# A change to a kernel

A Trainium2 kernel in raw Bass. Each change is traced through the code before it is run; then its result is given, and at the end why.

## The inputs

From the reference program:

~~~python
kernel_name = 'mk_perceiver_d2_seqx_r4_7ed8b7'
~~~

The reference program's inputs, by name, type and shape:

~~~text
x: float32 [16, 64, 256]
ctx_768: float32 [16, 1601, 192]
mask_BxS_bf1: bool [16, 64]
mask_BxS2_bf1: bool [16, 1601]
L0_xattn_Wq: float32 [256, 256]
L0_xattn_bq: float32 [256]
L0_xattn_Wk: float32 [192, 256]
L0_xattn_bk: float32 [256]
L0_xattn_Wv: float32 [192, 256]
L0_xattn_bv: float32 [256]
L0_xattn_Wo: float32 [256, 256]
L0_xattn_bo: float32 [256]
L0_attn_Wh: float32 [256, 256]
L0_attn_bh: float32 [256]
L0_attn_Wq: float32 [256, 256]
L0_attn_bq: float32 [256]
L0_attn_Wk: float32 [256, 256]
L0_attn_bk: float32 [256]
L0_attn_Wv: float32 [256, 256]
L0_attn_bv: float32 [256]
L0_attn_beta: float32 [256]
L0_attn_ln_w: float32 [256]
L0_attn_ln_b: float32 [256]
L0_attn_Wo: float32 [256, 256]
L0_attn_bo: float32 [256]
L0_ffn_gate_w: float32 [16, 256]
L0_ffn_w_gate: float32 [16, 256, 128]
L0_ffn_w_up: float32 [16, 256, 128]
L0_ffn_w_down: float32 [16, 128, 256]
L0_ffn_ws_gate: float32 [256, 128]
L0_ffn_ws_up: float32 [256, 128]
L0_ffn_ws_down: float32 [128, 256]
L1_xattn_Wq: float32 [256, 128]
L1_xattn_Wk: float32 [192, 128]
L1_xattn_Wv: float32 [192, 256]
L1_xattn_W_film_in: float32 [256, 512]
L1_xattn_b_film_in: float32 [512]
L1_xattn_W_film_out: float32 [256, 512]
L1_xattn_b_film_out: float32 [512]
L1_xattn_g_norm_in: float32 [256]
L1_xattn_b_norm_in: float32 [256]
L1_xattn_g_norm_out: float32 [256]
L1_xattn_b_norm_out: float32 [256]
L1_xattn_g_ffn: float32 [256]
L1_xattn_b_ffn: float32 [256]
L1_xattn_W1: float32 [256, 1024]
L1_xattn_b1: float32 [1024]
L1_xattn_W2: float32 [1024, 256]
L1_xattn_b2: float32 [256]
L1_xattn_log_dt: float32 [256]
L1_xattn_A_re: float32 [256, 64]
L1_xattn_A_im: float32 [256, 64]
L1_xattn_C_re: float32 [256, 64]
L1_xattn_C_im: float32 [256, 64]
L1_xattn_D_skip: float32 [256]
L1_xattn_mod_gate: float32 []
L1_attn_q_w: float32 [256, 256]
L1_attn_k_w: float32 [256, 256]
L1_attn_v_w: float32 [256, 256]
L1_attn_w1: float32 [32, 256]
L1_attn_w2: float32 [1024, 32]
L1_attn_conv_w: float32 [1024, 3]
L1_attn_bt_w: float32 [32, 256]
L1_attn_bt_b: float32 [32]
L1_attn_o_w: float32 [256, 512]
L1_attn_omega: float32 [1, 1, 1, 2]
L1_attn_phi: float32 [1, 1, 1, 2]
L1_ffn_gate_w: float32 [256, 8]
L1_ffn_w1: float32 [8, 256, 1024]
L1_ffn_w2: float32 [8, 1024, 256]
~~~

## The kernel

This version passes the check below. Parts that the changes do not touch are left out, as marked.

~~~python
from contextlib import ExitStack
import concourse.bass as bass
from concourse import mybir
ALU = mybir.AluOpType
ACT = mybir.ActivationFunctionType
AX = mybir.AxisListType
F32 = mybir.dt.float32
U32 = mybir.dt.uint32
U8 = mybir.dt.uint8
ds = bass.ds
P = 128
B, T, D = 16, 64, 256
TILES = B * T // P
KD = D // P
C, CH = 192, 96
NK = 1601
KC = -(-NK // P)
KLAST = NK - (KC - 1) * P
# ... lines 19 to 23 left out
def first_then_loop(eng, count):
    yield 0
    with eng.Fori(1, count) as i:
        yield i
class Core:
    def __init__(self, nc, ctx, ins):
        self.nc, self.ctx, self.ins = nc, ctx, ins
# ... lines 31 to 35 left out
        self.ones = ctx.enter_context(nc.sbuf_tensor("ones_row", [1, P], F32))
        self.zero = ctx.enter_context(nc.sbuf_tensor("zero_column", [P, 1], F32))
        self.psum = ctx.enter_context(nc.psum_tensor("psum", [P, 8, 512], F32))
        self.made = self.sem("start_constants")
        self.flat = self.psum[:, :, :].rearrange("p b n -> p (b n)")
    def plain(self, eng, *waits):
        for sem, value in waits:
            eng.wait_ge(sem, value)
        self.carried = (self.carried + 1) % 4
        eng.memset(self.carrier[:, self.carried:self.carried + 1], 0.0)
    def sem(self, name):
        return self.ctx.enter_context(self.nc.semaphore(name))
    def stage(self, build):
        with ExitStack() as stack:
            taken = []
            def sem(name):
                taken.append(stack.enter_context(self.nc.semaphore(name)))
                return taken[-1]
# ... lines 54 to 56 left out
            with self.nc.Block() as block:
                @block.gpsimd
                def _(pool):
                    first = 0
                    for n in range(1, len(numbers) + 1):
                        if n == len(numbers) or numbers[n] != numbers[n - 1] + 1:
                            pool.sem_clear(range(numbers[first], numbers[n - 1] + 1))
                            first = n
class Chain:
    def __init__(self, sem, eng, base=0):
        self.sem, self.eng, self.base, self.n = sem, eng, base, 0
    def step(self, ins):
        ins.then_inc(self.sem, 1)
        self.n += 1
# ... lines 71 to 77 left out
class LayerNorm:
    def __init__(self, core, stack, name, transposed=True, source=None, affine=None):
        self.core, self.name = core, name
        self.source, self.affine = source or core.x, affine
        nc = core.nc
        sb = lambda n, s: stack.enter_context(nc.sbuf_tensor(f"{name}_ln_{n}", s, F32))
# ... lines 84 to 110 left out
    def tensor(self, pe):
        for g in range(TILES // 2):
            pe.wait_ge(self.xn_ready, 2 * g + 2)
            for k in range(KD):
                for u in range(2):
                    last = self.core.nc.tensor.transpose(
# ... lines 117 to 119 left out
    def scalar(self, act):
# ... lines 121 to 125 left out
        for g in range(TILES // 2):
            act.wait_ge(self.turned, g + 1)
            if self.affine:
                gain, bias, loaded, count = self.affine
                act.wait_ge(loaded, count)
                for k in range(KD):
                    a.activation(self.xnT[:, k, 2 * g * P:(2 * g + 2) * P],
                                 self.core.psum[:, g, k * 2 * P:(k + 1) * 2 * P], ACT.Identity,
                                 bias=bias[:, k:k + 1], scale=gain[:, k:k + 1]).then_inc(self.xnT_ready, 1)
# ... lines 135 to 163 left out
def cross_attention(core):
    nc, ins, ps, flat = core.nc, core.ins, core.psum, core.flat
    DH, PAIRS = 16, 8
    with ExitStack() as stack:
        sb = lambda n, s: stack.enter_context(nc.sbuf_tensor(f"xa_{n}", s, F32))
        sem = lambda n: core.sem(f"xa_{n}")
# ... lines 170 to 177 left out
        ctxT = sb("ctxT", [CH, 2, 2, NK])
# ... lines 179 to 182 left out
        nmax2, nmax = sb("nmax2", [P, 2]), sb("nmax", [P, 2])
# ... lines 184 to 189 left out
        ctx_loaded = [sem(f"ctx_loaded{i}") for i in range(2)]
# ... lines 191 to 195 left out
        t_ps, t_act, t_dve = sem("probs_turned"), sem("probT_by_act"), sem("probT_by_dve")
# ... lines 197 to 200 left out
        TCOL = 4 * 512
# ... lines 202 to 220 left out
        def _(pe):
# ... lines 222 to 249 left out
            def scores(n, u):
                r = 32 * (u % 4)
                for s, (a, z) in enumerate(SPLITS):
                    if s == 0:
                        pe.wait_ge(e_lo, n)
                    if s == 2:
                        pe.wait_ge(e_hi, n)
                    mm = nc.tensor.matmul(flat[:, a:z], qbd[r:r + 32, u // 4, :, :], kT[r:r + 32, u // 4, a:z],
                                          start=True, stop=True)
                    if s % 2:
                        mm.then_inc(s_lo if s == 1 else s_hi, 1)
# ... lines 261 to 311 left out
        def _(act):
            ln.scalar(act)
            act.wait_ge(bias_scaled, 1)
            for n in range(2):
                for m in range(KD):
                    act.wait_ge(q_ps, 2 * n + m + 1)
                    nc.scalar.activation(qT[:, m, n * 512:(n + 1) * 512], ps[:, QPS + 2 * n + m, :], ACT.Identity,
                                         bias=bq[:, m:m + 1], scale=DH ** -0.5).then_inc(q_sb, 1)
# ... lines 320 to 323 left out
            for i in first_then_loop(act, TILES):
                for h in range(2):
                    nb = 2 * i + h
                    for m in range(2):
                        for n, (a, z) in enumerate(SPLITS):
                            act.wait_ge(k_ps, 8 * nb + 4 * m + n + 1)
                            nc.scalar.activation(kT[:, m, a:z], flat[:, a:z], ACT.Identity,
                                                 bias=bk[:, m:m + 1]).then_inc(k_sb, 1)
                    for u in range(PAIRS):
# ... lines 333 to 336 left out
                        nc.scalar.activation(prob[:, u % 2, 0:KLO], flat[:, 0:KLO], ACT.Exp,
                                             bias=nmax[:, u % 2:u % 2 + 1], accum_out=psums[:, u, 0:1]).then_inc(e_lo, 1)
                        nc.scalar.activation(prob[:, u % 2, KLO:NK], flat[:, KLO:NK], ACT.Exp,
                                             bias=nmax[:, u % 2:u % 2 + 1], accum_out=psums[:, u, 1:2]).then_inc(e_hi, 1)
            turned(PAIRS * B - 1)
        @block.vector
        def _(dve):
# ... lines 344 to 356 left out
            def scale(n, u):
# ... lines 358 to 364 left out
            def maximum(n, u):
                dve.wait_ge(s_lo, n + 1)
                nc.vector.tensor_reduce(nmax2[:, 0:1], flat[:, 0:KLO], AX.X, ALU.max, negate=True).then_inc(max_step, 1)
                dve.wait_ge(s_hi, n + 1)
                nc.vector.tensor_reduce(nmax2[:, 1:2], flat[:, KLO:NK], AX.X, ALU.max, negate=True).then_inc(max_step, 1)
                dve.wait_ge(max_step, 2 * n + 2)
                nc.vector.tensor_tensor(nmax[:, u % 2:u % 2 + 1], nmax2[:, 0:1], nmax2[:, 1:2], ALU.min).then_inc(max_ready, 1)
            def outputs(nb, h):
                dve.wait_ge(pv_done, PAIRS * nb + 8)
# ... lines 374 to 385 left out
            for i in first_then_loop(dve, TILES):
                for h in range(2):
                    nb = 2 * i + h
                    first_batch = isinstance(nb, int) and nb == 0
                    if not first_batch:
                        scale(PAIRS * nb - 1, 7)
                        dve.wait_ge(s_hi, PAIRS * nb)
# ... lines 393 to 401 left out
                    for g in range(7):
# ... lines 403 to 406 left out
                        else:
                            nc.vector.tensor_copy(v[0:KLAST, 12, :], ps[0:KLAST, 4, 0:D]).then_inc(v_sb, 1)
# ... lines 409 to 417 left out
def linear_attention(core):
    nc, ins, ps = core.nc, core.ins, core.psum
    PAIRS = TILES // 2
    with ExitStack() as stack:
        sb = lambda n, s: stack.enter_context(nc.sbuf_tensor(f"la_{n}", s, F32))
        sem = lambda n: core.sem(f"la_{n}")
# ... lines 424 to 427 left out
        gain, bias = sb("gain", [P, D]), sb("bias", [P, D])
# ... lines 429 to 442 left out
        step, var_ready, std_ready, gated = sem("vector_step"), sem("var_ready"), sem("std_ready"), sem("gated")
# ... lines 444 to 448 left out
        def _(sp):
# ... lines 450 to 453 left out
            sp.dma_start(bias[:], ins["la_bias"].broadcast_to([P, D])).then_inc(w_loaded, 16)
        @block.gpsimd
        def _(pool):
            nc.gpsimd.memset(v1[:, :, :, 1, :], 1.0).then_inc(ones_made, 1)
            pool.wait_ge(ln.xnT_ready, TILES // 2)
            for i in first_then_loop(pool, PAIRS):
                pool.wait_ge(h_ps, 2 * i)
                pool.wait_ge(q_ps, i)
                nc.gpsimd.tensor_copy(xt[:], ln.xnT[:, :, ds(i * 2 * P, 2 * P)]).then_inc(xt_ready, 1)
        @block.tensor
        def _(pe):
# ... lines 465 to 468 left out
            for i in first_then_loop(pe, PAIRS):
# ... lines 470 to 476 left out
                for u in range(2):
# ... lines 478 to 480 left out
                    nc.tensor.matmul(ps[:, 1 + 2 * u, :], core.ones[:], bkv[:], start=False, stop=True).then_inc(kv_ps, 1)
                for u in range(2):
# ... lines 483 to 486 left out
                    nc.tensor.matmul(ps[:, 2 + 2 * u, 0:D], core.ones[:], beta[:], start=False, stop=True).then_inc(h_ps, 1)
# ... lines 488 to 520 left out
        def _(act):
# ... lines 522 to 524 left out
            for i in first_then_loop(act, PAIRS):
                act.wait_ge(q_ps, i + 1)
                for m in range(KD):
                    nc.scalar.activation(qT[:, m, :], ps[:, 0, m * D:(m + 1) * D], ACT.Sigmoid,
                                         bias=bq[:, m:m + 1]).then_inc(q_sb, 1)
                for u in range(2):
                    act.wait_ge(kv_ps, 2 * i + u + 1)
                    nc.scalar.activation(k[:, u, :], ps[:, 1 + 2 * u, 0:D], ACT.Sigmoid, bias=core.zero[:]).then_inc(k_sb, 1)
                    nc.scalar.activation(v1[:, u, :, 0, :], ps[:, 1 + 2 * u, D:2 * D].rearrange("p (a b) -> p a b", a=KD),
                                         ACT.Copy).then_inc(v_sb, 1)
                act.wait_ge(var_ready, i + 1)
                nc.scalar.activation(std[:], std[:], ACT.Sqrt, bias=core.zero[:]).then_inc(std_ready, 1)
                act.wait_ge(turned, i + 1)
                nc.scalar.activation(gT[:].rearrange("p a b c -> p (a b c)"), ps[:, 5, :], ACT.Copy).then_inc(gT_ready, 1)
        @block.vector
        def _(dve):
# ... lines 541 to 544 left out
            mask = blocks[:].unsqueeze(1).unsqueeze(3).broadcast_to([P, 4, P // 16, 16])
            for i in first_then_loop(dve, PAIRS):
# ... lines 547 to 565 left out
                for u in range(2):
                    nc.vector.tensor_scalar(attn[:, u, :, :], attn[:, u, :, :], mv[:, u, 0:1], std[:, u:u + 1],
                                            ALU.subtract, ALU.mult).then_inc(affine, 1)
# ... lines 569 to 573 left out
                nc.vector.tensor_tensor(a2, a2, wide(bias), ALU.add).then_inc(affine, 1)
# ... lines 575 to 581 left out
def experts_top2(core):
    nc, ins, ps = core.nc, core.ins, core.psum
    E, M, SCALE = 16, 128, 2.5
    with ExitStack() as stack:
        sb = lambda n, s, t=F32: stack.enter_context(nc.sbuf_tensor(f"m2_{n}", s, t))
        sem = lambda n: core.sem(f"m2_{n}")
# ... lines 588 to 591 left out
        scores = sb("scores", [P, TILES, E])
        top, at = sb("top", [P, TILES, 8]), sb("at", [P, TILES, 8], U32)
# ... lines 594 to 597 left out
        part = sb("part", [P, 2, TILES, E])
# ... lines 599 to 602 left out
        r_ps, r_sb, step, made = sem("router_in_psum"), sem("scores_ready"), sem("route_step"), sem("index_made")
        gu_ps, silu_sb, hid_sb, y_ps, x_done = sem("gate_up_in_psum"), sem("silu_ready"), sem("hidden_ready"), sem("y_in_psum"), sem("x_done")
        block = stack.enter_context(nc.Block())
        def load(sp, e, slot):
            sp.dma_start(wgu[:, slot], ins["m2_gate_up"][ds(e, 1)].rearrange("a p k g m -> p (a k) g m")
                         ).then_inc(e_loaded[slot], 16)
            sp.dma_start(wd[:, slot, :], ins["m2_down"][ds(e, 1)].rearrange("a m n -> m (a n)")).then_inc(e_loaded[slot], 16)
# ... lines 610 to 630 left out
        def _(pe):
# ... lines 632 to 640 left out
            def turn(j, slot, loads):
                pe.wait_ge(e_loaded[slot], 32 * loads)
# ... lines 643 to 662 left out
        def _(act):
            ln.scalar(act)
            act.wait_ge(r_ps, 1)
            nc.scalar.activation(scores[:].rearrange("p a b -> p (a b)"), ps[:, 4, 0:TILES * E], ACT.Sigmoid,
                                 bias=core.zero[:]).then_inc(r_sb, 1)
            def turn(j):
                for n in range(2):
                    act.wait_ge(gu_ps, 2 * j + n + 1)
                    act.wait_ge(hid_sb, 2 * j)
                    nc.scalar.activation(silu[:, n, :], ps[:, 2 * n, :], ACT.Silu, bias=core.zero[:]).then_inc(silu_sb, 1)
            turn(0)
            for i in first_then_loop(act, E // 2):
# ... lines 675 to 677 left out
        def _(dve):
# ... lines 679 to 681 left out
            v, c = nc.vector, Chain(step, dve)
            for t in range(TILES):
                c.step(v.max(top[:, t, :], scores[:, t, :]))
            c.wait()
            for t in range(TILES):
                c.step(v.max_index(at[:, t, :], top[:, t, :], scores[:, t, :]))
            c.step(v.tensor_tensor(tsum[:], top[:, :, 0], top[:, :, 1], ALU.add))
            c.wait()
            c.step(v.tensor_copy(atf[:], at[:]))
            c.link(v.tensor_scalar(tsum[:], tsum[:], 1e-20, None, ALU.add))
            c.link(v.reciprocal(tsum[:], tsum[:]))
            c.link(v.scalar_tensor_tensor(weight[:], top[:, :, 0:2], SCALE, tsum[:].unsqueeze(2).broadcast_to([P, TILES, 2]),
                                          ALU.mult, ALU.mult))
            for t in range(TILES):
                for r in range(2):
                    c.step(v.tensor_scalar(part[:, r, t, :], index[:], atf[:, t, r:r + 1], weight[:, t, r:r + 1],
                                           ALU.is_equal, ALU.mult))
            c.wait()
            c.link(v.tensor_tensor(route[:, 0:E, :].rearrange("p e t -> p t e"), part[:, 0], part[:, 1], ALU.add))
            def turn(j, slot, e):
# ... lines 702 to 705 left out
                for g in range(4):
                    dve.wait_ge(y_ps, 4 * j + g + 1)
                    for t in (2 * g, 2 * g + 1):
                        w = route[:, ds(e, 1), t] if not isinstance(e, int) else route[:, e:e + 1, t]
                        last = v.scalar_tensor_tensor(core.x[:, t, :], ps[:, 4 + g, (t % 2) * D:(t % 2 + 1) * D],
                                                      w, core.x[:, t, :], ALU.mult, ALU.add)
                    last.then_inc(x_done, 1)
            turn(0, 0, E)
            for i in first_then_loop(dve, E // 2):
                turn(2 * i + 1, 1, 2 * i)
                turn(2 * i + 2, 0, 2 * i + 1)
class Filter:
# ... lines 718 to 722 left out
    def __init__(self, core):
        nc = core.nc
        self.core = core
        keep = lambda n, s: core.ctx.enter_context(nc.sbuf_tensor(f"filter_{n}", s, F32))
# ... lines 727 to 731 left out
    def factors(self, core):
        nc, ins, N = core.nc, core.ins, self.N
        NA = KD * N
        with ExitStack() as stack:
# ... lines 736 to 742 left out
            loaded, counted, step = core.sem("filter_loaded"), core.sem("filter_pos"), core.sem("filter_step")
# ... lines 744 to 757 left out
            def _(act):
                act.wait_ge(loaded, 8 * 16)
                nc.scalar.activation(dt[:], dt[:], ACT.Exp, bias=core.zero[:]).then_inc(dt_ready, 1)
                act.wait_ge(args_ready, 1)
                nc.scalar.activation(grow[:], grow[:], ACT.Exp, bias=core.zero[:]).then_inc(waves, 1)
                nc.scalar.activation(sine[:], angle[:], ACT.Sin, bias=core.zero[:]).then_inc(waves, 1)
                nc.scalar.activation(cosine[:], cosarg[:], ACT.Sin, bias=core.zero[:]).then_inc(waves, 1)
            @block.vector
            def _(dve):
                v, c = nc.vector, Chain(step, dve)
# ... lines 768 to 771 left out
                for k in range(KD):
                    c.step(v.tensor_scalar(grow[:, k * N:(k + 1) * N], a_re[:, k, :], dt[:, k:k + 1], None, ALU.mult))
                    c.step(v.tensor_scalar(angle[:, k * N:(k + 1) * N], a_im[:, k, :], dt[:, k:k + 1], None, ALU.mult))
                c.link(v.tensor_scalar(angle[:, NA:], pos[:], omega[:, 0:1], phi[:, 0:1], ALU.mult, ALU.add))
                c.link(v.tensor_scalar(turns[:], angle[:], self.INV_TURN, self.MAGIC, ALU.mult, ALU.add))
                c.link(v.tensor_scalar(turns[:], turns[:], self.MAGIC, None, ALU.subtract))
                for part in self.TURN:
                    c.link(v.scalar_tensor_tensor(angle[:], turns[:], -part, angle[:], ALU.mult, ALU.add))
# ... lines 780 to 790 left out
                c.step(v.tensor_copy(self.rotary[:, 0, :], cosine[:, NA:]))
                c.step(v.tensor_copy(self.rotary[:, 1, :], sine[:, NA:]))
# ... lines 793 to 798 left out
                tt(t2[:], t2[:], nr[:], ALU.subtract)
# ... lines 800 to 803 left out
                tt(self.gr[:], self.gr[:], m[:], ALU.subtract)
# ... lines 805 to 807 left out
                c.step(v.tensor_scalar(self.gr[:], self.gr[:], 2.0, None, ALU.mult))
                c.link(v.tensor_scalar(self.gi[:], self.gi[:], 2.0, None, ALU.mult))
    def powers(self, core, stack, pool):
        nc, N, L = core.nc, self.N, self.L
        sb = lambda n, s: stack.enter_context(nc.sbuf_tensor(f"powers_{n}", s, F32))
# ... lines 813 to 817 left out
        for k in range(KD):
            zr, zi = self.zr[:, k, :], self.zi[:, k, :]
            c.step(nc.gpsimd.tensor_copy(wr[:, 0, :], self.gr[:, k, :]))
            c.link(nc.gpsimd.tensor_copy(wi[:, 0, :], self.gi[:, k, :]))
            s = 1
            while s < L:
# ... lines 824 to 827 left out
                tt(wr[:, s:2 * s, :], a, b, ALU.subtract)
                if 2 * s < L:
                    tt(a, wr[:, 0:s, :], wide(zi), ALU.mult)
                    tt(b, wi[:, 0:s, :], wide(zr), ALU.mult)
                    tt(wi[:, s:2 * s, :], a, b, ALU.add)
                    tt(s1[:], zr, zi, ALU.mult)
                    tt(zr, zr, zr, ALU.mult)
                    tt(zi, zi, zi, ALU.mult)
                    tt(zr, zr, zi, ALU.subtract)
                    tt(zi, s1[:], s1[:], ALU.add)
                s *= 2
            m = N // 2
            while m:
                tt(wr[:, :, 0:m], wr[:, :, 0:m], wr[:, :, m:2 * m], ALU.add)
                m //= 2
            c.link(nc.gpsimd.tensor_copy(self.kernel[:, k, :], wr[:, :, 0]))
            tt(self.kernel[:, k, 0:1], self.kernel[:, k, 0:1], self.skip[:, k:k + 1], ALU.add)
def topk_attention(core, xn, cT, ln):
    nc, ins, ps, flat = core.nc, core.ins, core.psum, core.flat
    H, DH, PAIRS, TOP = 4, 32, 2, 32
    MASKED, TAKEN = 1e30, -3e38
    with ExitStack() as stack:
        sb = lambda n, s, t=F32: stack.enter_context(nc.sbuf_tensor(f"tk_{n}", s, t))
        sem = lambda n: core.sem(f"tk_{n}")
# ... lines 852 to 860 stand in the diff
        top, etop = sb("top", [P, 2, TOP]), sb("exp_top", [P, TOP])
        nmax, total, scale = sb("nmax", [P, 2]), sb("total", [P, 2]), sb("scale", [P, 2])
        minus1, inverted = sb("minus1", [P, 1]), sem("total_inverted")
        tmt, tmt_ready = sb("tile_token_mask", [P, 2]), sem("tile_token_mask")
        part = sb("cT_by_pair", [CH, PAIRS, 2, TILES * P])
        fold = sb("fold", [P, T])
        cs = sb("cs", [P, C])
# ... lines 868 to 873 stand in the diff
        TCOL = 4 * 512
# ... lines 875 to 880 stand in the diff
            sp.dma_start(wq[:], ins["tk_wq"]).then_inc(w_loaded, 16)
# ... lines 882 to 903 stand in the diff
            nc.gpsimd.tensor_tensor(fold[:], core.ident[:, 0:T], core.ident[:, T:P], ALU.add).then_inc(fold_ready, 1)
            pool.wait_ge(tm_ready, 1)
# ... lines 906 to 929 stand in the diff
            pe.wait_ge(w_loaded, 4 * 16)
            for n in range(2):
                pe.wait_ge(ln.xnT_ready, 2 * n + 2)
                for k in range(KD):
                    mm = nc.tensor.matmul(ps[:, 4 + n, :], wq[:, k, :], ln.xnT[:, k, n * 512:(n + 1) * 512],
                                          start=(k == 0), stop=(k == KD - 1))
                mm.then_inc(q_ps, 1)
            g = 0
            for n in range(2):
                pe.wait_ge(q_sb, n + 1)
                for h in range(H):
                    for c in range(2):
                        if g >= 4:
                            pe.wait_ge(qw_sb, g - 3)
                        nc.tensor.matmul(ps[0:CH, g % 4, :], wkT[DH * h:DH * h + DH, c * CH:(c + 1) * CH],
                                         qT[DH * h:DH * h + DH, n * 512:(n + 1) * 512], start=True, stop=True).then_inc(qw_ps, 1)
# ... lines 946 to 962 stand in the diff
                for c in (KC - 1, *range(KC - 1)):
                    mm = nc.tensor.transpose(flat[0:width(c), TCOL + c * P:TCOL + (c + 1) * P],
                                             e_all[:, c * P:c * P + width(c)], core.ident[:])
# ... lines 966 to 971 stand in the diff
                mm.then_inc(c_ps, 1)
                pe.wait_ge(cs_ready, n + 1)
                for c in range(2):
                    mm = nc.tensor.matmul(ps[0:CH, 4, c * T:(c + 1) * T], cs[:, c * CH:(c + 1) * CH], fold[:],
                                          start=True, stop=True)
# ... lines 977 to 990 stand in the diff
            for n in range(2):
                act.wait_ge(q_ps, n + 1)
                nc.scalar.activation(qT[:, n * 512:(n + 1) * 512], ps[:, 4 + n, :], ACT.Copy,
                                     scale=DH ** -0.5).then_inc(q_sb, 1)
            g = 0
            for n in range(2):
                for h in range(H):
                    for c in range(2):
# ... lines 999 to 1045 stand in the diff
            for i in first_then_loop(dve, TILES):
# ... lines 1047 to 1053 stand in the diff
                        c.step(nc.vector.max(best, src))
                        c.wait_plain(core)
                        c.step(nc.vector.match_replace(left[:, u % 2, :], best, src, TAKEN))
                        c.wait_plain(core)
                    nc.vector.tensor_scalar(nmax[:, u % 2:u % 2 + 1], top[:, u % 2, 0:1], -1.0, None,
                                            ALU.mult).then_inc(picked, 1)
                    assert c.n == STEPS
            dve.wait_ge(f_sb, 4 * TILES)
            nc.vector.tensor_tensor(cT[:], part[:, 0], part[:, 1], ALU.add).then_inc(c_done, 1)
def filtered_ffn(core, xn, cT, kernel):
    nc, ins, ps = core.nc, core.ins, core.psum
    HID = 1024
    NT = TILES * P
    with ExitStack() as stack:
        sb = lambda n, s: stack.enter_context(nc.sbuf_tensor(f"ff_{n}", s, F32))
        sem = lambda n: core.sem(f"ff_{n}")
        wv, wf = sb("wv", [CH, 2, D]), sb("film", [P, KD, 4 * D])
        film_bias, gate = sb("film_bias", [P, 8]), sb("gate", [P, 1])
        params = sb("params", [P, 4, KD])
        w1, w2, b1, b2 = sb("w1", [P, KD, HID]), sb("w2", [P, HID // P, D]), sb("b1", [P, HID // P]), sb("b2", [1, D])
        gain, bias = sb("gain", [P, D]), sb("bias", [P, D])
        ct = sb("ct", [P, KD, NT])
        film = sb("film_out", [P, 4, KD, NT])
# ... lines 1077 to 1079 left out
        step, conv, y_ready = sem("step"), [sem(f"filtered{k}") for k in range(KD)], sem("y_ready")
        y_ps, xt_ready, h_ps, h_sb, f_ps, f_done, affine = sem("y_turned"), sem("xt_ready"), sem("hidden_in_psum"), sem("hidden_ready"), sem("ffn_in_psum"), sem("ffn_added"), sem("affine")
        with ExitStack() as inner:
# ... lines 1083 to 1085 left out
            def _(sp):
# ... lines 1087 to 1091 left out
                sp.dma_start(bias[:], ins["ff_bias"].broadcast_to([P, D])).then_inc(w_loaded, 16)
# ... lines 1093 to 1115 left out
            def _(act):
                ln.scalar(act)
                for n in range(2):
                    for m in range(KD):
                        act.wait_ge(ct_ps, 2 * n + m + 1)
                        nc.scalar.activation(ct[:, m, n * 512:(n + 1) * 512], ps[:, 4 + 2 * n + m, :],
                                             ACT.Copy).then_inc(ct_sb, 1)
                act.wait_ge(bias_ready, 2)
                g = 0
                for j in range(8):
                    for n in range(2):
                        act.wait_ge(film_ps, g + 1)
                        nc.scalar.activation(film[:, j // 2, j % 2, n * 512:(n + 1) * 512], ps[:, 4 + g % 4, :],
                                             ACT.Identity, bias=film_bias[:, j:j + 1], scale=gate[:]).then_inc(film_sb, 1)
                        g += 1
            @block.vector
            def _(dve):
                ln.vector(dve)
                v, c = nc.vector, Chain(step, dve)
# ... lines 1135 to 1144 left out
                batch = lambda a, k: a[:, k, :].rearrange("p (b t) -> p b t", b=B)
# ... lines 1146 to 1177 left out
        with ExitStack() as inner:
# ... lines 1179 to 1182 left out
            def _(pe):
# ... lines 1184 to 1195 left out
                for t in range(TILES):
# ... lines 1197 to 1202 left out
                    nc.tensor.matmul(ps[:, t % 4, 0:D], core.ones[:], b2[:], start=False, stop=True).then_inc(f_ps, 1)
            @block.scalar
            def _(act):
                ln.scalar(act)
                g = 0
                for n in range(2):
                    for j in range(HID // P):
                        act.wait_ge(h_ps, g + 1)
                        nc.scalar.activation(hid[:, j, n * 512:(n + 1) * 512], ps[:, 4 + g % 4, :], ACT.Gelu,
                                             bias=b1[:, j:j + 1]).then_inc(h_sb, 1)
                        g += 1
            @block.vector
            def _(dve):
                ln.vector(dve)
                for t in range(TILES):
                    dve.wait_ge(f_ps, t + 1)
                    nc.vector.tensor_tensor(xn[:, t, :], ps[:, t % 4, 0:D], xn[:, t, :], ALU.add).then_inc(f_done, 1)
        with ExitStack() as inner:
# ... lines 1221 to 1226 left out
            def _(dve):
# ... lines 1228 to 1232 left out
                c.link(nc.vector.tensor_tensor(ln.xn[:], ln.xn[:], wide(bias), ALU.add))
                c.link(nc.vector.tensor_tensor(core.x[:], core.x[:], ln.xn[:], ALU.add))
def filtered_cross_attention(core):
    nc = core.nc
    with ExitStack() as stack:
        ln = LayerNorm(core, stack, "tk")
        cT = stack.enter_context(nc.sbuf_tensor("cT", [CH, 2, TILES * P], F32))
        topk_attention(core, ln.xn, cT, ln)
        filtered_ffn(core, ln.xn, cT, core.filter.kernel)
def path_attention(core):
    nc, ins, ps, flat = core.nc, core.ins, core.psum, core.flat
    G, NT = 4, TILES * P
    LEVELS = (2, 4, 8, 16, 32)
    with ExitStack() as stack:
        sb = lambda n, s: stack.enter_context(nc.sbuf_tensor(f"pa_{n}", s, F32))
        sem = lambda n: core.sem(f"pa_{n}")
# ... lines 1249 to 1252 left out
        same = sb("same_block", [P, P])
# ... lines 1254 to 1260 left out
        with ExitStack() as inner:
# ... lines 1262 to 1272 left out
            step, p_ps, p_sb = sem("step"), sem("proj_in_psum"), sem("proj_ready")
# ... lines 1274 to 1374 left out
            def _(act):
                ln.scalar(act)
                for n in range(2):
                    act.wait_ge(l_ps, n + 1)
                    nc.scalar.activation(w32[:, n * 512:(n + 1) * 512], ps[0:32, 4 + n, :], ACT.Copy).then_inc(l_sb, 1)
                act.wait_ge(w_loaded, 6 * 16)
                m = 0
                for g in range(G):
                    for a in range(2):
                        for n in range(2):
                            act.wait_ge(r_ps, 4 * g + 2 * a + n + 1)
                            act.wait_ge(c_done, 2 * g)
                            nc.scalar.activation(raw[:, a, n * 512:(n + 1) * 512], ps[:, 2 * a + n, :],
                                                 ACT.Copy).then_inc(r_sb, 1)
                    for _ in range(3):
                        kind, dst = SLABS[m // G]
                        for n in range(2):
                            act.wait_ge(p_ps, 2 * m + n + 1)
                            o = dst[:, m % G, n * 512:(n + 1) * 512]
                            if kind == "beta":
                                nc.scalar.activation(o, ps[:, 6 + n, :], ACT.Sigmoid, bias=bb[:, m % G:m % G + 1]).then_inc(p_sb, 1)
                            else:
                                nc.scalar.activation(o, ps[:, 6 + n, :], ACT.Copy).then_inc(p_sb, 1)
                        m += 1
                    act.wait_ge(c_done, 2 * g + 2)
                    nc.scalar.activation(ab[:], ab[:], ACT.Silu, bias=core.zero[:]).then_inc(s_done, 1)
                    for n in range(2):
                        act.wait_ge(n_ps, 2 * g + n + 1)
                        nc.scalar.activation(ab[:, 0, n * 512:(n + 1) * 512], ps[:, 4 + n, :], ACT.Sqrt,
                                             bias=eps[:]).then_inc(n_sb, 1)
                for n in range(4):
                    act.wait_ge(v_ps, n + 1)
                    nc.scalar.activation(v2[:, 4 * n:4 * n + 4, :].rearrange("p b c -> p (b c)"), ps[:, n, :],
                                         ACT.Copy).then_inc(v_sb, 1)
# ... lines 1409 to 1460 left out
        x_ps, x_sb, t_ps, inv_sb, t_done = (sem(n) for n in
# ... lines 1462 to 1464 left out
        log_ps, log_sb, max_step, shifted, e_done, sum_step, den_ready = (sem(n) for n in
# ... lines 1466 to 1471 left out
        with ExitStack() as inner:
# ... lines 1473 to 1482 left out
            def _(pool):
                g_ = nc.gpsimd
                g_.memset(qwn[:], 0.0).then_inc(zeroed, 1)
                def batch(b, first):
# ... lines 1487 to 1516 left out
                    g_.tensor_copy(vt[:], v2[:, ds(b, 1), :].rearrange("p a c -> p (a c)")).then_inc(vt_ready, 1)
# ... lines 1518 to 1521 left out
            def _(pe):
# ... lines 1523 to 1550 left out
                def weigh(b):
                    pe.wait_ge(pt_sb, 2 * b + 2)
                    pe.wait_ge(vt_ready, b + 1)
                    for c in range(8):
                        for e in range(2):
                            mm = mmul(ps[:, 2 + e, c * 16:(c + 1) * 16], probT[T * e:T * e + T, c, :],
                                      vt[T * e:T * e + T, c * 16:(c + 1) * 16], start=True, stop=True)
                    mm.then_inc(o_ps, 1)
# ... lines 1559 to 1756 left out
def expert_choice(core):
    nc, ins, ps = core.nc, core.ins, core.psum
    E, HID, CAP = 8, 1024, 16
    J, SLOTS = HID // P, B * CAP
    NT, PER = TILES * P, SLOTS // TILES
    with ExitStack() as stack:
        sb = lambda n, s, t=F32: stack.enter_context(nc.sbuf_tensor(f"ec_{n}", s, t))
        sem = lambda n: core.sem(f"ec_{n}")
# ... lines 1765 to 1769 left out
        pT, one, cum = sb("pT", [E, NT]), sb("one", [E, NT]), sb("cum", [E, NT])
        top = sb("top", [E, B, 8])
# ... lines 1772 to 1780 left out
        made, g_ps, step, shifted, e_done, p_ready = (sem(n) for n in ("made", "scores_in_psum", "step", "shifted", "exp_done", "p_ready"))
# ... lines 1782 to 1786 left out
        def _(sp):
            def load(e, s):
                sp.dma_start(w1[:, s], ins["ec_w1"][ds(e, 1)].rearrange("a p k n -> p (a k) n")).then_inc(e_loaded[s], 16)
                sp.dma_start(w2[:, s], ins["ec_w2"][ds(e, 1)].rearrange("a p j n -> p (a j) n")).then_inc(e_loaded[s], 16)
# ... lines 1791 to 1938 left out
        core = Core(nc, ctx, ins)
        start(core)
        core.filter = None
# ... lines 1942 to 1997 left out
    ctx = np.zeros((B, KC * P, C), np.float32)
# ... lines 1999 to 2027 left out
def kernel(**inputs):
# ... lines 2029 to 2032 left out
    arrays, ins = {}, {}
    for name, a in laid_out({k: np.asarray(v) for k, v in inputs.items()}, np).items():
        a = np.ascontiguousarray(a)
        arrays[f"in_{name}"] = a
        ins[name] = nc.dram_tensor(f"in_{name}", a.shape, mybir.dt.from_np(a.dtype), kind="ExternalInput").ap()
# ... lines 2038 to 2042 left out
~~~

## The check

Each version is built for the chip and then run in the instruction-level simulator with its race detector on. The run must end, and the outputs must be finite and agree with the reference within bounds. A version can fail by a data race, a semaphore race, a deadlock, NaN or inf, wrong values, a read of memory that it has not written, or a refusal by the build. The simulator fills memory that was never written with NaN and refuses most reads of bytes that still belong to an earlier tile.

## Change 1, to the kernel above

~~~diff
--- before.py
+++ after.py
@@ -852,9 +852,9 @@
         wq, wkT = sb("wq", [P, KD, P]), sb("wkT", [P, C])
         qT = sb("qT", [P, TILES * P])
         qw = sb("qw", [CH, 2, H, TILES * P])
-        qwt = sb("qwt", [CH, 2 * PAIRS, 2, 2 * T])
-        ctxT, ctx = sb("ctxT", [CH, 2, 2, NK]), sb("ctx", [P, 2, KC, C])
-        mask8, mask = sb("mask8", [1, 2, NK], U8), sb("mask", [1, 2, NK])
+        qwt = sb("qwt", [CH + 1, 2 * PAIRS, 2, 2 * T])
+        ctxT, ctx = sb("ctxT", [CH + 1, 2, 2, NK]), sb("ctx", [P, 2, KC, C])
+        row, mask8 = slice(CH, CH + 1), sb("mask8", [CH + 1, 2, NK], U8)
         tmask8, tmask = sb("tmask8", [P, B], U8), sb("tmask", [P, B])
         s, left = sb("scores", [P, 2, NK]), sb("left", [P, 2, NK])
         e_all, e_left, aT = sb("exp_all", [P, NK]), sb("exp_left", [P, NK]), sb("attnT", [P, KC, P])
@@ -868,6 +868,7 @@
         w_loaded, q_ps, q_sb, qw_ps, qw_sb = sem("weights_loaded"), sem("q_in_psum"), sem("q_ready"), sem("qw_in_psum"), sem("qw_ready")
         tm_ready, fold_ready, qwt_ready, mask_ready = sem("token_mask"), sem("fold_ready"), sem("qw_tile_ready"), sem("mask_ready")
         ctx_loaded = [sem(f"ctx_loaded{i}") for i in range(2)]
+        ctxT_loaded, ones_ready = [sem(f"ctxT_loaded{i}") for i in range(2)], sem("ones_ready")
         s_ps, s_sb, step, picked, top_ready = sem("scores_in_psum"), sem("scores_ready"), sem("pick_step"), sem("picked"), sem("top_ready")
         c_done, e_done, a_ready, scale_ready = sem("cT_ready"), sem("exp_done"), sem("attn_ready"), sem("scale_ready")
         t_ps, t_sb, c_ps, cs_ready, f_ps, f_sb = sem("attn_turned"), sem("attnT_ready"), sem("c_in_psum"), sem("c_scaled"), sem("c_folded"), sem("folded_ready")
@@ -875,6 +876,11 @@
         CCOL = TCOL + KC * P
         FCOL = CCOL + C
         STEPS = 8
+        def two_before(i, u, step):
+            if u >= 2:
+                step(i, u - 2)
+            elif not isinstance(i, int):
+                step(i - 1, u + 2)
         block = stack.enter_context(nc.Block())
         @block.sync
         def _(sp):
@@ -882,22 +888,35 @@
             sp.dma_start(wkT[:], ins["tk_wkT"]).then_inc(w_loaded, 16)
             for h in range(2):
                 sp.dma_start(tmask8[T * h:T * h + T, :], ins["tk_token_mask"]).then_inc(w_loaded, 16)
+            def load_turned(b, h):
+                sp.dma_start(ctxT[0:CH, h, :, :], ins["ctxT"][ds(b, 1)].rearrange("a k c n -> c (a k) n")
+                             ).then_inc(ctxT_loaded[h], 16)
+                sp.dma_start(mask8[row, h, :], ins["tk_mask"][ds(b, 1), :]).then_inc(ctxT_loaded[h], 16)
             def load(b, h):
-                sp.dma_start(ctxT[:, h, :, :], ins["ctxT"][ds(b, 1)].rearrange("a k c n -> c (a k) n")
-                             ).then_inc(ctx_loaded[h], 16)
                 sp.dma_start(ctx[:, h, :, :], ins["ctx"][ds(b, 1)].rearrange("a p k c -> p (a k) c")
                              ).then_inc(ctx_loaded[h], 16)
-                sp.dma_start(mask8[:, h, :], ins["tk_mask"][ds(b, 1), :]).then_inc(ctx_loaded[h], 16)
-            load(0, 0)
-            for i in first_then_loop(sp, TILES - 1):
-                sp.wait_ge(c_ps, 4 * i)
+            def loads(i, first=False, last=False):
+                if not first:
+                    sp.wait_ge(s_ps, 4 * i)
+                load_turned(2 * i + 1, 1)
+                if not first:
+                    sp.wait_ge(c_ps, 4 * i - 2)
+                load(2 * i, 0)
+                if not last:
+                    sp.wait_ge(s_ps, 4 * i + 2)
+                    load_turned(2 * i + 2, 0)
+                if not first:
+                    sp.wait_ge(c_ps, 4 * i)
                 load(2 * i + 1, 1)
-                sp.wait_ge(c_ps, 4 * i + 2)
-                load(2 * i + 2, 0)
-            sp.wait_ge(c_ps, 4 * (TILES - 1))
-            load(B - 1, 1)
+            load_turned(0, 0)
+            loads(0, first=True)
+            with sp.Fori(1, TILES - 1) as i:
+                loads(i)
+            loads(TILES - 1, last=True)
         @block.gpsimd
         def _(pool):
+            nc.gpsimd.memset(qwt[row, 0:PAIRS], 1.0).then_inc(ones_ready, 1)
+            pool.wait_ge(ones_ready, 1)
             pool.wait_ge(w_loaded, 4 * 16)
             nc.gpsimd.tensor_copy(tmask[:], tmask8[:]).then_inc(tm_ready, 1)
             nc.gpsimd.memset(minus1[:], -1.0).then_inc(inverted, 1)
@@ -906,24 +925,30 @@
             nc.gpsimd.tensor_scalar(tmask[:], tmask[:], 1.0 / H, None, ALU.mult).then_inc(tm_ready, 1)
             pool.wait_ge(tm_ready, 2)
             pool.wait_ge(qw_sb, 16)
+            def attention(i, u):
+                n = 4 * i + u
+                if u == 0:
+                    pool.wait_ge(scale_ready, n)
+                    nc.gpsimd.tensor_copy(tmt[:], tmask[:, ds(2 * i, 2)]).then_inc(tmt_ready, 1)
+                pool.wait_ge(e_done, n + 1)
+                nc.gpsimd.tensor_tensor(e_all[:], e_all[:], e_left[:], ALU.subtract).then_inc(a_ready, 1)
+                one = slice(u % 2, u % 2 + 1)
+                nc.gpsimd.tensor_tensor(total[:, one], total[:, one], minus1[:], ALU.pow).then_inc(inverted, 1)
+                pool.wait_ge(inverted, n + 2)
+                if u == 0:
+                    pool.wait_ge(tmt_ready, i + 1)
+                nc.gpsimd.tensor_tensor(scale[:, one], tmt[:, u // 2:u // 2 + 1], total[:, one],
+                                        ALU.mult).then_inc(scale_ready, 1)
             for i in first_then_loop(pool, TILES):
                 pool.wait_ge(s_ps, 4 * i)
                 for h in range(2):
-                    nc.gpsimd.tensor_copy(qwt[:, :, h, :].rearrange("p a (b t) -> p a b t", b=2),
+                    nc.gpsimd.tensor_copy(qwt[0:CH, :, h, :].rearrange("p a (b t) -> p a b t", b=2),
                                           qw[:, :, :, ds(i * P + h * T, T)].rearrange("p c (g b) t -> p (c g) b t", b=2)
                                           ).then_inc(qwt_ready, 1)
-                pool.wait_ge(scale_ready, 4 * i)
-                nc.gpsimd.tensor_copy(tmt[:], tmask[:, ds(2 * i, 2)]).then_inc(tmt_ready, 1)
                 for u in range(4):
-                    pool.wait_ge(e_done, 4 * i + u + 1)
-                    nc.gpsimd.tensor_tensor(e_all[:], e_all[:], e_left[:], ALU.subtract).then_inc(a_ready, 1)
-                    one = slice(u % 2, u % 2 + 1)
-                    nc.gpsimd.tensor_tensor(total[:, one], total[:, one], minus1[:], ALU.pow).then_inc(inverted, 1)
-                    pool.wait_ge(inverted, 4 * i + u + 2)
-                    if u == 0:
-                        pool.wait_ge(tmt_ready, i + 1)
-                    nc.gpsimd.tensor_tensor(scale[:, one], tmt[:, u // 2:u // 2 + 1], total[:, one],
-                                            ALU.mult).then_inc(scale_ready, 1)
+                    two_before(i, u, attention)
+            attention(TILES - 1, 2)
+            attention(TILES - 1, 3)
         @block.tensor
         def _(pe):
             ln.tensor(pe)
@@ -946,17 +971,18 @@
                         g += 1
             pe.wait_ge(qw_sb, 16)
             pe.wait_ge(fold_ready, 1)
-            def scores(i, h, g):
-                n = 4 * i + 2 * h + g
-                pe.wait_ge(s_sb, n)
+            pe.wait_ge(ones_ready, 1)
+            def scores(i, u):
+                h, g = divmod(u, PAIRS)
+                if g == 0:
+                    pe.wait_ge(mask_ready, 2 * i + h + 1)
+                pe.wait_ge(s_sb, 4 * i + u)
                 for a, z in SPLITS:
-                    for c in range(2):
-                        nc.tensor.matmul(flat[:, a:z], qwt[:, 2 * c + g, h, :],
-                                         ctxT[:, h, c, a:z], start=(c == 0), stop=False)
-                    mm = nc.tensor.matmul(flat[:, a:z], core.ones[:], mask[:, h, a:z], start=False, stop=True)
+                    nc.tensor.matmul(flat[:, a:z], qwt[0:CH + 1, g, h, :], ctxT[0:CH + 1, h, 0, a:z], start=True, stop=False)
+                    mm = nc.tensor.matmul(flat[:, a:z], qwt[0:CH, 2 + g, h, :], ctxT[0:CH, h, 1, a:z], start=False, stop=True)
                 mm.then_inc(s_ps, 1)
-            def weigh(i, h, g):
-                n = 4 * i + 2 * h + g
+            def weigh(i, u):
+                h, n = u // PAIRS, 4 * i + u
                 pe.wait_ge(a_ready, n + 1)
                 pe.wait_ge(cs_ready, n)
                 pe.wait_ge(f_sb, n)
@@ -966,6 +992,7 @@
                     if c in (KC - 1, KC - 2):
                         mm.then_inc(t_ps, 1)
                 pe.wait_ge(t_sb, 2 * n + 2)
+                pe.wait_ge(ctx_loaded[h], 16 * i + 16)
                 for c in range(KC):
                     mm = nc.tensor.matmul(flat[:, CCOL:CCOL + C], aT[0:width(c), c, :], ctx[0:width(c), h, c, :],
                                           start=(c == 0), stop=(c == KC - 1))
@@ -977,14 +1004,11 @@
                 mm.then_inc(f_ps, 1)
             for i in first_then_loop(pe, TILES):
                 pe.wait_ge(qwt_ready, 2 * i + 2)
-                for h in range(2):
-                    pe.wait_ge(ctx_loaded[h], 48 * i + 48)
-                    pe.wait_ge(mask_ready, 2 * i + h + 1)
-                    for g in range(PAIRS):
-                        scores(i, h, g)
-                        if h or g:
-                            weigh(i, *divmod(2 * h + g - 1, 2))
-                weigh(i, 1, 1)
+                for u in range(4):
+                    scores(i, u)
+                    two_before(i, u, weigh)
+            weigh(TILES - 1, 2)
+            weigh(TILES - 1, 3)
         @block.scalar
         def _(act):
             ln.scalar(act)
@@ -999,47 +1023,48 @@
                         act.wait_ge(qw_ps, g + 1)
                         nc.scalar.activation(qw[:, c, h, n * 512:(n + 1) * 512], ps[0:CH, g % 4, :], ACT.Copy).then_inc(qw_sb, 1)
                         g += 1
+            def bring(i, u):
+                n = 4 * i + u
+                act.wait_ge(s_ps, n + 1)
+                if u >= 2 or not isinstance(i, int):
+                    act.wait_ge(e_done, n - 1)
+                nc.scalar.activation(s[:, u % 2, :], flat[:, 0:NK], ACT.Copy).then_inc(s_sb, 1)
+            def exps(i, u):
+                n, one = 4 * i + u, slice(u % 2, u % 2 + 1)
+                act.wait_ge(picked, n + 1)
+                act.wait_ge(t_ps, 2 * n)
+                if u >= 2 or not isinstance(i, int):
+                    act.wait_ge(scale_ready, n - 1)
+                nc.scalar.activation(etop[:], top[:, u % 2, :], ACT.Exp, bias=nmax[:, one], accum_out=total[:, one])
+                nc.scalar.activation(e_all[:], s[:, u % 2, :], ACT.Exp, bias=nmax[:, one])
+                act.wait_ge(a_ready, n)
+                nc.scalar.activation(e_left[:], left[:, u % 2, :], ACT.Exp, bias=nmax[:, one]).then_inc(e_done, 1)
+            def rest(i, u):
+                n = 4 * i + u
+                act.wait_ge(t_ps, 2 * n + 1)
+                nc.scalar.activation(aT[0:KLAST, KC - 1, :], ps[0:KLAST, 7, 0:P], ACT.Copy).then_inc(t_sb, 1)
+                act.wait_ge(t_ps, 2 * n + 2)
+                nc.scalar.activation(aT[:, 0:KC - 1, :].rearrange("p a b -> p (a b)"),
+                                     flat[:, TCOL:TCOL + (KC - 1) * P], ACT.Copy).then_inc(t_sb, 1)
+                act.wait_ge(c_ps, n + 1)
+                act.wait_ge(scale_ready, n + 1)
+                nc.scalar.activation(cs[:], flat[:, CCOL:CCOL + C], ACT.Copy, scale=scale[:, u % 2:u % 2 + 1]).then_inc(cs_ready, 1)
+                act.wait_ge(f_ps, n + 1)
+                nc.scalar.activation(part[:, u % 2, :, ds((2 * i + u // 2) * T, T)],
+                                     ps[0:CH, 4, 0:2 * T].rearrange("p (c t) -> p c t", c=2), ACT.Copy).then_inc(f_sb, 1)
             for i in first_then_loop(act, TILES):
-                def bring(u):
-                    n = 4 * i + u
-                    act.wait_ge(s_ps, n + 1)
-                    if u > 1:
-                        act.wait_ge(picked, n - 1)
-                        act.wait_ge(e_done, n - 1)
-                    nc.scalar.activation(s[:, u % 2, :], flat[:, 0:NK], ACT.Copy).then_inc(s_sb, 1)
-                def exps(u):
-                    n, one = 4 * i + u, slice(u % 2, u % 2 + 1)
-                    act.wait_ge(picked, n + 1)
-                    act.wait_ge(t_ps, 2 * n)
-                    if u > 1:
-                        act.wait_ge(scale_ready, n - 1)
-                    nc.scalar.activation(etop[:], top[:, u % 2, :], ACT.Exp, bias=nmax[:, one], accum_out=total[:, one])
-                    nc.scalar.activation(e_all[:], s[:, u % 2, :], ACT.Exp, bias=nmax[:, one])
-                    act.wait_ge(a_ready, n)
-                    nc.scalar.activation(e_left[:], left[:, u % 2, :], ACT.Exp, bias=nmax[:, one]).then_inc(e_done, 1)
-                def rest(u):
-                    n = 4 * i + u
-                    act.wait_ge(t_ps, 2 * n + 1)
-                    nc.scalar.activation(aT[0:KLAST, KC - 1, :], ps[0:KLAST, 7, 0:P], ACT.Copy).then_inc(t_sb, 1)
-                    act.wait_ge(t_ps, 2 * n + 2)
-                    nc.scalar.activation(aT[:, 0:KC - 1, :].rearrange("p a b -> p (a b)"),
-                                         flat[:, TCOL:TCOL + (KC - 1) * P], ACT.Copy).then_inc(t_sb, 1)
-                    act.wait_ge(c_ps, n + 1)
-                    act.wait_ge(scale_ready, n + 1)
-                    nc.scalar.activation(cs[:], flat[:, CCOL:CCOL + C], ACT.Copy, scale=scale[:, u % 2:u % 2 + 1]).then_inc(cs_ready, 1)
-                    act.wait_ge(f_ps, n + 1)
-                    nc.scalar.activation(part[:, u % 2, :, ds((2 * i + u // 2) * T, T)],
-                                         ps[0:CH, 4, 0:2 * T].rearrange("p (c t) -> p c t", c=2), ACT.Copy).then_inc(f_sb, 1)
-                for h in range(2):
-                    act.wait_ge(ctx_loaded[h], 48 * i + 48)
-                    nc.scalar.activation(mask[:, h, :], mask8[:, h, :], ACT.Copy, scale=MASKED, bias=-MASKED
-                                         ).then_inc(mask_ready, 1)
-                bring(0)
                 for u in range(4):
-                    if u < 3:
-                        bring(u + 1)
-                    exps(u)
-                    rest(u)
+                    if u % 2 == 0:
+                        h = u // 2
+                        act.wait_ge(ctxT_loaded[h], 32 * i + 32)
+                        nc.scalar.activation(ctxT[row, h, 0, :], mask8[row, h, :], ACT.Copy, scale=MASKED, bias=-MASKED
+                                             ).then_inc(mask_ready, 1)
+                    two_before(i, u, exps)
+                    bring(i, u)
+                    two_before(i, u, rest)
+            for u in (2, 3):
+                exps(TILES - 1, u)
+                rest(TILES - 1, u)
         @block.vector
         def _(dve):
             ln.vector(dve)
@@ -1047,7 +1072,7 @@
                 for u in range(4):
                     n = 4 * i + u
                     c = Chain(step, dve, STEPS * n)
-                    core.plain(dve, (s_sb, n + 1), (e_done, n - 1 if u > 1 else 4 * i))
+                    core.plain(dve, (s_sb, n + 1))
                     for r in range(TOP // 8):
                         best = top[:, u % 2, 8 * r:8 * r + 8]
                         src = s[:, u % 2, :] if r == 0 else left[:, u % 2, :]
~~~

### Trace

1. The diff, hunk by hunk.
 - Allocations: `qwt` and `ctxT` grow from 96 to 97 partitions. `mask8` becomes 97 partitions. The fp32 `mask` goes. `row` is partition 96.
 - Semaphores: `ctxT_loaded[0..1]` and `ones_ready` are new.
 - Helper: `two_before` calls a step for pair n-2.
 - SP: `load_turned` (ctxT and mask8) is split from `load` (ctx), with a new order and new waits.
 - Pool: a memset of the ones row, then `attention` delayed by two pairs.
 - PE: `scores` uses K=97 then K=96, `weigh` is delayed by two and waits on `ctx_loaded`.
 - ACT: the mask goes into `ctxT[row, h, 0, :]`; the order per pair is `exps(n-2)`, `bring(n)`, `rest(n-2)`.
 - DVE: the wait on `e_done` is dropped.

2. Space and operands. SBUF bytes are reserved on every partition, so row 96 costs nothing, and `mask` gives back 2*1601*4 = 12808 bytes. The new row starts at partition 96, a quadrant start, for the Pool memset and the ACT write. ACT's input and output start on the same partition. Both matmul operands cover partitions 0 to 96, and 97 rows fit the array. The mask DMA moves [1, 1601] on both sides. No operand is illegal.

3. Who writes row 96? `nc.gpsimd.memset(qwt[row, 0:PAIRS], 1.0)` fills slots 0 and 1, both h, all 128 columns. `scores` reads `qwt[0:CH + 1, g, h, :]` with g in 0 and 1 only; slots 2 and 3 are read over `0:CH`. PE has `pe.wait_ge(ones_ready, 1)`. The later copies go to `qwt[0:CH, ...]`, so the ones survive. `ctxT[row, h, 0, :]` is written over all NK by ACT, and c=1 is read without its row. Every byte read has a writer.

4. Arithmetic. The old third matmul added 1 * mask. Now row 96 multiplies 1 by mask*1e30 - 1e30, giving 0 or -1e30. It is added once, because only c=0 carries it. `start=True` is on the first and `stop=True` on the second matmul of each split. The sum is the same.

5. Does `scores` see the loaded ctxT and mask? ACT waits `ctxT_loaded[h] >= 32*i + 32`; two DMAs of 16 per batch make 32, 64, ..., 256. It then increments `mask_ready`, and PE waits for 2i+h+1: tile 0 gives 1 and 2, tile 7 gives 15 and 16. The DMA page of the Trainium skill says that only the full increments show all data landed; the wait takes both full counts. Could the next load's increments leak into that wait? The next `load_turned` for h=1 waits `s_ps >= 4*i`, that for h=0 `s_ps >= 4*i + 2`. Those scores needed the earlier mask, so ACT had passed its wait. No leak.

6. ctxT reuse. Before batch 2i+1 loads, s_ps 4i means pair 4i-1, the last h=1 reader, is done. Before batch 2i+2 loads, s_ps 4i+2 means pair 4i+1, the last h=0 reader, is done. ACT's rewrite of row 96 follows that DMA, hence those readers too. mask8 was read before `mask_ready`, which precedes those scores. The reuse is ordered.

7. ctx reuse. `load(2*i, 0)` follows c_ps 4i-2, so pair 4i-3, the last h=0 pair of tile i-1, is finished. `load(2*i + 1, 1)` follows c_ps 4i, pair 4i-1. PE waits `16*i + 16`, the (i+1)th load of that slot. Tile 0 gives 16; tile 7 gives 128, with loads 14 and 15. The Fori covers 1 to 6 and the last call skips batch 16. Counts agree.

8. Can SP lock the loop? Take tile 1.
 - s_ps 4 comes from scores(3).
 - c_ps 2 comes from weigh(1), which PE runs right after scores(3).
 - load(2,0) is needed by weigh(4) after scores(6).
 - s_ps 6 comes from scores(5), which needs mask h=0 of batch 2, issued in `loads(0)` after s_ps 2.
 - c_ps 4 comes from weigh(3), after scores(5).
 - load(3,1) is needed by weigh(6), after scores(8), and scores(8) needs batch 4 turned, issued before it.
 
 At i=0, `load_turned(0, 0)` precedes everything, so s_ps 2 is reachable. No cycle through SP.

9. Cycle among PE, ACT, Pool and DVE, pair n in the middle. ACT `exps(n-2)` needs picked n-1, t_ps 2n-4, scale_ready n-3 and a_ready n-2; all come from pairs up to n-2, already past scores. `bring(n)` needs scores(n), which needs s_sb n from `bring(n-1)` and weigh(n-3) ahead of it on PE; `rest(n-3)` served that in the previous ACT slot. `rest(n-2)` needs weigh(n-2), which needs attention(n-2), which needs e_done n-1, just given. Pool at a tile start waits s_ps 4i, reached after `bring(4i-2)`; it has already issued attention(4i-3), which PE needs only after scores(4i-1). The loop drains. The tail runs `exps`, `rest`, `attention` and `weigh` for 30 and 31 in matching order.

10. DVE lost `(e_done, ...)`. Does it overwrite `left`, `top` or `nmax` while ACT reads pair n-2? `s_sb >= n + 1` comes from `bring(n)`, which first waits `e_done >= n - 1` for u >= 2 or a register i. Pair 2 waits for 1 and pair 4 for 3; pairs 0 and 1 have no predecessor. ScalarE queues are strict FIFO by the PSUM page of the Trainium skill, and the e_done increment follows the `etop` and `e_all` reads. The order is carried through `s_sb`.

11. `bring` lost its wait on picked. DVE's reads of `s` for pair n-2 end before picked n-1, which `exps(n-2)` waited for. ACT's own read of `s` is covered by e_done n-1. Closed.

12. Two-slot buffers with the deeper pipeline. `scale[n%2]` is rewritten by attention(n) after e_done n+1; `exps(n)` sits behind `rest(n-2)`, its last reader, on ACT. `total` is rewritten after scale_ready n-1. `tmt` is rewritten after scale_ready n at u=0, so pair n-1 is done with it. `e_all` waits t_ps 2n and `e_left` waits a_ready n. Each single buffer has its guard.

13. PSUM. Scores use banks 0 to 3, and the next scores wait s_sb n, the copy out. Transposes use columns 2048 to 3711, the context columns 3712 to 3903 of bank 7, and the fold bank 4; weigh(n) waits cs_ready n and f_sb n, so ACT has left banks 7 and 4. aT is rewritten in `rest(n)` after c_ps n in `rest(n-1)`. The delay adds no same-bank overlap.

14. Index forms. `two_before` at i=0, u<2 skips; for a register i it passes i-1 with u 2 or 3, so n = 4i-2 and 4i-1. `part` takes batch 2(i-1)+1, correct. Each of the 32 pairs is visited once.

15. No fault stands. The riskiest access is DVE's overwrite of `left` and `top` without its own e_done wait, closed by `act.wait_ge(e_done, n - 1)` ahead of the `s_sb` increment in `bring`. The forecast is that the version passes.

Verdict before the run: it passes the check (chance of passing: 90 in 100).

### Result

The version passed the check.

## Why change 1 passed

A near version failed with a data race:

~~~text
RaceCondition: Serialization hazard (Pool instruction with Q7 core 6 writing SBUF partitions 96-111 then Pool instruction with Q7 core 0 writing SBUF partitions 96-111): the earlier instruction is Pool instruction #156 and engine Pool is only synchronized with Pool instructions through #154 when the current instruction issues; two Q7 cores both reading, or both writing, the same 16 SBUF partitions at the same time can corrupt data and hang the Pool engine (seen on trn2 hardware). Make the Pool engine wait for the earlier instruction's completion before it issues the current one.
Earlier instruction:
[cut]
~~~

From that version to this one:

~~~diff
--- before.py
+++ after.py
@@ -916,8 +916,9 @@
         @block.gpsimd
         def _(pool):
+            nc.gpsimd.memset(qwt[row, 0:PAIRS], 1.0).then_inc(ones_ready, 1)
+            pool.wait_ge(ones_ready, 1)
             pool.wait_ge(w_loaded, 4 * 16)
             nc.gpsimd.tensor_copy(tmask[:], tmask8[:]).then_inc(tm_ready, 1)
             nc.gpsimd.memset(minus1[:], -1.0).then_inc(inverted, 1)
-            nc.gpsimd.memset(qwt[row, 0:PAIRS], 1.0).then_inc(ones_ready, 1)
             nc.gpsimd.tensor_tensor(fold[:], core.ident[:, 0:T], core.ident[:, T:P], ALU.add).then_inc(fold_ready, 1)
             pool.wait_ge(tm_ready, 1)
~~~

The easiest place to break was Pool's new `nc.gpsimd.memset(qwt[row, 0:PAIRS], 1.0)`. Its operand starts at partition 96, so Q7 core 0, counted from that start, writes partition 96. In a Pool instruction that starts at partition 0 and covers all 128, such as `nc.gpsimd.memset(minus1[:], -1.0)`, core 6 serves 96-111.

The GPSIMD page says consecutive Pool instructions are no barrier between cores. The message gives the deciding rule: two cores both reading, or both writing, the same 16 partitions at once are a hazard. It goes by partitions and names no buffer.

The near version issued the row memset directly after the `minus1` memset. Its message names core 6, then core 0, both writing 96-111, with synchronization only through #154. The later instruction is the row memset: it is the only one that the repair moves, and its core 0 writes partition 96. The earlier one, #156, is likely the `minus1` memset; the cut text does not name it.

This version issues the row memset first in the printed Pool body. `pool.wait_ge(ones_ready, 1)` then holds back every later Pool instruction until it completes, so `tmask`, `minus1` and `fold` cannot overlap it. Part of what Pool ran before this block is left out. The later copies into `qwt[0:CH, ...]` cover partitions 0-95 and leave row 96 alone. The pass is a simulator result; a chip is not run.

The trace in hindsight. The forecast was right, but the trace did not close the risk shown by the near run. Step 2 checked the operand at partition 96 for its start only, and step 3 quoted `pe.wait_ge(ones_ready, 1)` without Pool's own wait on `ones_ready`. No step mapped Q7 cores, and step 15 called DVE's overwrite the riskiest access. The counts hold on recount: 12808 bytes, 32 to 256 for `ctxT_loaded`, 16 to 128 for `ctx_loaded`, transposes to column 3711 and context 3712 to 3903. Steps 5 to 14 did the deciding work on the pipelining, and the clean run settles their ordering doubts for the simulator.

To carry over. When a change adds a Pool instruction whose operand starts at a nonzero partition, count its Q7 cores from that start and check that a completion wait or an explicit drain separates it from neighbouring Pool instructions in which another core serves the same 16 partitions, both reading or both writing, even in a different buffer.
